# A change to a kernel

A Trainium2 kernel in Tile for eight cores. Each change is traced through the code before it is run; then its result is given, and at the end why.

## The inputs

From the reference program:

~~~python
kernel_name = 'mk_prb_d1_jaxref_r8_9a3f7e'
_drawn_inputs = setup_float32
def setup_float32(seed: int=0):
    np.random.seed(seed)
    _w = jnp.asarray
    def _L0_attn_setup():
        import jax, jax.numpy as jnp
        import numpy as np
        B, S, E, H = (4, 256, 128, 16)
        D = E // H
        def _split_heads(x):
            b, s, _ = x.shape
            return x.reshape(b, s, H, D).transpose(0, 2, 1, 3)
        key = jax.random.key(0)
        ks = jax.random.split(key, 6)
        scale = 1.0 / np.sqrt(E)
        return {'inputs': jax.random.normal(ks[0], (B, S, E), dtype=jnp.float32), 'Wq': jax.random.normal(ks[1], (E, E), dtype=jnp.float32) * scale, 'bq': jnp.zeros((E,), dtype=jnp.float32), 'Wk': jax.random.normal(ks[2], (E, E), dtype=jnp.float32) * scale, 'bk': jnp.zeros((E,), dtype=jnp.float32), 'Wv': jax.random.normal(ks[3], (E, E), dtype=jnp.float32) * scale, 'bv': jnp.zeros((E,), dtype=jnp.float32), 'Wo': jax.random.normal(ks[4], (E, E), dtype=jnp.float32) * scale, 'bo': jnp.zeros((E,), dtype=jnp.float32)}
    _L0_attn_in = _L0_attn_setup()
    def _L0_ffn_setup():
        import jax, jax.numpy as jnp
        import numpy as np
        TOP_K = 2
        key = jax.random.key(0)
        k0, k1, k2, k3, k4 = jax.random.split(key, 5)
        B, S, D, H, E = (4, 256, 128, 256, 8)
        x = jax.random.normal(k0, (B, S, D), dtype=jnp.float32)
        router_w = jax.random.normal(k1, (E, D), dtype=jnp.float32) * D ** (-0.5)
        w_gate = jax.random.normal(k2, (E, D, H), dtype=jnp.float32) * D ** (-0.5)
        w_up = jax.random.normal(k3, (E, D, H), dtype=jnp.float32) * D ** (-0.5)
        w_down = jax.random.normal(k4, (E, H, D), dtype=jnp.float32) * H ** (-0.5)
        return {'x': x, 'router_w': router_w, 'w_gate': w_gate, 'w_up': w_up, 'w_down': w_down}
    _L0_ffn_in = _L0_ffn_setup()
    _d = {'L0_attn_inputs': _L0_attn_in['inputs'], 'L0_attn_Wq': _L0_attn_in['Wq'], 'L0_attn_bq': _L0_attn_in['bq'], 'L0_attn_Wk': _L0_attn_in['Wk'], 'L0_attn_bk': _L0_attn_in['bk'], 'L0_attn_Wv': _L0_attn_in['Wv'], 'L0_attn_bv': _L0_attn_in['bv'], 'L0_attn_Wo': _L0_attn_in['Wo'], 'L0_attn_bo': _L0_attn_in['bo'], 'L0_ffn_router_w': _L0_ffn_in['router_w'], 'L0_ffn_w_gate': _L0_ffn_in['w_gate'], 'L0_ffn_w_up': _L0_ffn_in['w_up'], 'L0_ffn_w_down': _L0_ffn_in['w_down']}
    _x0 = _d['L0_attn_inputs']
    _d['L0_attn_inputs'] = jax.random.normal(jax.random.fold_in(jax.random.key(0), 1), (4, 1024, 128), dtype=_x0.dtype)
    del _x0
    return _d
def setup_float32(seed=0):
    import zlib
    import numpy as np
    out = dict(_drawn_inputs(seed))
    spreads = {'L0_attn_bq': (0.0, 0.8),
     'L0_attn_bk': (0.0, 0.8),
     'L0_attn_bv': (0.0, 0.1),
     'L0_attn_bo': (0.0, 0.1)}
    factors = {}
    for name, (base, spread) in spreads.items():
        noise = np.random.default_rng([zlib.crc32(name.encode()), seed]).standard_normal(out[name].shape)
        drawn = base * np.exp(spread * noise) if base else spread * noise
        out[name] = jnp.asarray(drawn.astype(out[name].dtype))
    for name, factor in factors.items():
        out[name] = (out[name] * factor).astype(out[name].dtype)
    return out
def setup_inputs():
    return {k: jnp.asarray(v).astype(jnp.bfloat16) for k, v in setup_float32(0).items()}
~~~

## The kernel

This version passes the check below.

~~~python
import concourse.bass as bass
from concourse import mybir
from concourse.libnrt import (
    PhysicalAddress,
    get_dma_mask_from_physical,
    logical_to_physical_core_id,
)
F32 = mybir.dt.float32
BF16 = mybir.dt.bfloat16
I32 = mybir.dt.int32
ALU = mybir.AluOpType
ACT = mybir.ActivationFunctionType
AX = mybir.AxisListType
SAFE_SCORE = 70.0
def input_shard_spec():
    return {"L0_attn_inputs": (("core_a", "core_b"), "hbm", None)}
def _constants(nc, cp):
    ident = cp.tile([128, 128], BF16, name="ident")
    nc.gpsimd.memset(ident[:], 1.0)
    nc.gpsimd.affine_select(
        out=ident[:], in_=ident[:], compare_op=ALU.is_equal, fill=0.0,
        base=0, pattern=[[-1, 128]], channel_multiplier=1,
    )
    scr = cp.tile([128, 2], F32, name="scr")
    nc.gpsimd.memset(scr[:], 1e-5)
    vext = cp.tile([128, 8, 16, 9], BF16, name="vext")
    nc.gpsimd.memset(vext[:, :, :, 8:9], 1.0)
    recv = cp.tile([128, 8, 512], BF16, name="recv")
    nc.gpsimd.memset(recv[:, 1:8].bitcast(F32), 0.0)
    xnTo = cp.tile([128, 512], BF16, name="xnTo")
    return ident, scr, vext, recv, xnTo
def kernel(tc, ins, outs):
    nc = tc.nc
    out = outs[0]
    x_in = ins["L0_attn_inputs"]
    Wq, Wk, Wv, Wo = (ins["L0_attn_" + n] for n in ("Wq", "Wk", "Wv", "Wo"))
    bq, bk, bv, bo = (ins["L0_attn_" + n] for n in ("bq", "bk", "bv", "bo"))
    rw, wg, wu, wd = (ins["L0_ffn_" + n] for n in ("router_w", "w_gate", "w_up", "w_down"))
    PE, DVE, POOL, SP, ACTE = (
        mybir.EngineType.PE,
        mybir.EngineType.DVE,
        mybir.EngineType.Pool,
        mybir.EngineType.SP,
        mybir.EngineType.Activation,
    )
    INV = 1.0 / (8.0**0.5)
    with (
        tc.sbuf_pool(name="const", bufs=1) as cp,
        tc.sbuf_pool(name="pp", bufs=3) as ppool,
        tc.sbuf_pool(name="hp", bufs=3) as hpool,
        tc.psum_pool(name="ps", bufs=1) as ps,
        tc.psum_pool(name="pw", bufs=1) as pw,
        tc.psum_pool(name="po", bufs=1) as po,
        tc.manual_schedule(),
        tc.collective(
            replica_groups=[list(range(8))],
            shared_outs=[(consts := _constants(nc, cp))[3][:], consts[4][:]], sems=4,
        ) as cc,
    ):
        ident, scr, vext, recv, xnTo = consts
        xs = cp.tile([128, 4, 128], BF16, name="xs")
        x_rows = x_in[0].rearrange("(p j) d -> p j d", j=4)
        nc.sync.dma_start(out=xs[:, 0:2], in_=x_rows[:, 0:2])
        nc.sync.dma_start(out=xs[:, 2:4], in_=x_rows[:, 2:4])
        wqk = cp.tile([128, 2, 128], BF16, name="wqk")
        wg_sb = cp.tile([128, 8, 256], BF16, name="wg_sb")
        nc.sync.dma_start(out=wg_sb[:, 0:4], in_=wg[0:4].rearrange("e d h -> d e h"))
        nc.sync.dma_start(out=wqk[:, 1], in_=Wk[:, :])
        nc.sync.dma_start(out=wqk[:, 0], in_=Wq[:, :])
        bqk = cp.tile([128, 2], BF16, name="bqk")
        nc.sync.dma_start(out=bqk[:, 0:1], in_=bq[:].unsqueeze(1))
        nc.sync.dma_start(out=bqk[:, 1:2], in_=bk[:].unsqueeze(1))
        nc.sync.dma_start(out=wg_sb[:, 4:8], in_=wg[4:8].rearrange("e d h -> d e h"))
        wvo = cp.tile([128, 2, 128], BF16, name="wvo")
        nc.sync.dma_start(out=wvo[:, 0], in_=Wv[:, :])
        bvo_bc = cp.tile([128, 2, 128], BF16, name="bvo_bc")
        nc.sync.dma_start(out=bvo_bc[:, 0], in_=bv[:].unsqueeze(0).to_broadcast([128, 128]))
        rw_sb = cp.tile([8, 128], BF16, name="rw_sb")
        nc.sync.dma_start(out=rw_sb[:], in_=rw[:, :])
        wu_sb = cp.tile([128, 8, 256], BF16, name="wu_sb")
        nc.sync.dma_start(out=bvo_bc[:, 1], in_=bo[:].unsqueeze(0).to_broadcast([128, 128]))
        wd_sb = cp.tile([128, 8, 2, 128], BF16, name="wd_sb")
        ones = cp.tile([128, 512], BF16, name="ones")
        nc.vector.memset(ones[:], 1.0)
        bcol = cp.tile([128, 2], F32, name="bcol")
        nc.scalar.activation(scr[:, 0:1], scr[:, 1:2], ACT.Sqrt)
        idv = ident[:].rearrange("p (g s d) -> p s g d", g=2, s=8)
        km = cp.tile([128, 8], F32, name="km")
        nc.vector.tensor_reduce(out=km[:], in_=idv, axis=AX.XY, op=ALU.add)
        kone = cp.tile([128, 9], F32, name="kone")
        nc.vector.tensor_reduce(out=kone[:, 0:8], in_=idv[:, :, :, 0], axis=AX.X, op=ALU.add)
        nc.vector.tensor_copy(out=kone[:, 8:9], in_=kone[:, 0:1])
        qm = cp.tile([128, 8], F32, name="qm")
        nc.vector.tensor_scalar(
            out=qm[:], in0=kone[:, 1:9], scalar1=-1.0, scalar2=1.0, op0=ALU.mult, op1=ALU.add
        )
        blk = cp.tile([128, 16], F32, name="blk")
        nc.vector.tensor_reduce(
            out=blk[:], in_=ident[:].rearrange("p (h d) -> p h d", d=8), axis=AX.X, op=ALU.add
        )
        warm = ps.tile([128, 2, 512], F32, name="warm", offset=8192)
        for i in range(64):
            nc.tensor.matmul(warm[:, i % 2, 0:64], lhsT=ones[:, 0:128], rhs=ones[:, 0:64], start=True, stop=True)
        stats = cp.tile([128, 4, 6], F32, name="stats")
        mv = cp.tile([128, 4, 2], F32, name="mv")
        rstd = cp.tile([128, 4], F32, name="rstd")
        std = cp.tile([128, 4], F32, name="std")
        xn = cp.tile([128, 4, 128], BF16, name="xn")
        xnTm = cp.tile([128, 512], BF16, name="xnTm")
        xnT = (xnTm, xnTo)
        def ln_stats(a, b):
            for j in range(a, b):
                nc.vector.bn_stats(out=stats[:, j], in_=xs[:, j])
            for j in range(a, b):
                nc.vector.bn_aggr(out=mv[:, j], in_=stats[:, j])
            nc.scalar.activation(std[:, a:b], mv[:, a:b, 1], ACT.Sqrt, bias=scr[:, 1:2])
        def ln_apply(j):
            nc.vector.tensor_scalar(
                out=xn[:, j], in0=xs[:, j], scalar1=mv[:, j, 0:1], scalar2=rstd[:, j : j + 1],
                op0=ALU.subtract, op1=ALU.mult,
            )
        qc = cp.tile([128, 512], BF16, name="qc")
        kc = cp.tile([128, 2, 512], BF16, name="kc")
        qT = cp.tile([128, 8, 512], BF16, name="qT")
        kT = cp.tile([128, 8, 2, 512], BF16, name="kT")
        sg = cp.tile([128, 16, 512], BF16, name="sg")
        def xtrans(js, pool, tag):
            tp = pool.tile([128, len(js), 128], BF16, name="tp", tag=tag)
            for i, j in enumerate(js):
                nc.tensor.transpose(tp[:, i], xn[:, j], ident[:])
            return tp
        def proj(i, h, pool, tag):
            w = pool.tile([128, 512], F32, name="w", tag=tag)
            nc.tensor.matmul(w[:], lhsT=wqk[:, i], rhs=xnT[h][:], start=True, stop=True)
            return w
        def gate_silu(c0, nc_, t0, nt, r):
            gp = ps.tile([128, nc_, nt], F32, name="gp", offset=4096 * r)
            for c in range(c0, c0 + nc_):
                nc.tensor.matmul(
                    gp[:, c - c0], lhsT=wg_sb[:, c // 2, (c % 2) * 128 : (c % 2 + 1) * 128],
                    rhs=xnTm[:, t0 : t0 + nt], start=True, stop=True,
                )
            nc.scalar.activation(sg[:, c0 : c0 + nc_, t0 : t0 + nt], gp[:], ACT.Silu)
        def kset(s, h):
            nc.gpsimd.tensor_scalar(
                out=kT[:, s, h], in0=kc[:, h], scalar1=km[:, s : s + 1], scalar2=kone[:, s + 1 : s + 2],
                op0=ALU.mult, op1=ALU.add,
            )
        def qset(s):
            nc.gpsimd.tensor_scalar(
                out=qT[:, s], in0=qc[:], scalar1=qm[:, s : s + 1], scalar2=0.0, op0=ALU.mult, op1=ALU.add
            )
        def bias(eng, dst, w, i):
            eng.tensor_scalar(out=dst, in0=w[:], scalar1=1.0, scalar2=bcol[:, i : i + 1], op0=ALU.mult, op1=ALU.add)
        def arms():
            for arm in tc.SwitchCoreId([POOL], n=128):
                base = arm.logical - arm.logical % 8
                yield arm, arm.logical % 8, [
                    logical_to_physical_core_id(base + k, arm.node_id_4) % 128 for k in range(8)
                ]
        def swap():
            for arm, r, phys in arms():
                to = PhysicalAddress.from_phys(phys[r ^ 1], node_id=arm.node_id_4)
                cc.remote_dma(
                    xnTo[:], xnTm[:], remote_sem=cc.sems[3], pid=to.pnc, routing_id=to.rid,
                    dma_engine_mask=get_dma_mask_from_physical(phys[r], phys[r ^ 1]),
                )
                cc.wait_entry_barrier(synchronizes=[recv[:], xnTo[:]])
                cc.wait_inc(
                    cc.sems[3], get_dma_mask_from_physical(phys[r ^ 1], phys[r]).bit_count(), acquire=[xnTo[:]]
                )
        def flat(t):
            return t[:].rearrange("p j t -> p (j t)")
        xmT = cp.tile([128, 4, 128], BF16, name="xmT")
        rwT = cp.tile([128, 8], BF16, name="rwT")
        lgc = cp.tile([128, 5, 8], F32, name="lgc")
        lg = cp.tile([128, 4, 8], F32, name="lg")
        mw = cp.tile([128, 4, 8], F32, name="mw")
        mx8 = cp.tile([128, 4, 8], F32, name="mx8")
        rep = cp.tile([128, 4, 8], F32, name="rep")
        sel = cp.tile([128, 4, 8], F32, name="sel")
        th = cp.tile([128, 4, 8], F32, name="th")
        gs = cp.tile([128, 4], F32, name="gs")
        gate = cp.tile([128, 4, 8], BF16, name="gate")
        am = cp.tile([128, 3], F32, name="am")
        pr = cp.tile([128, 1], F32, name="pr")
        bmax = cp.tile([1, 1], F32, name="bmax")
        okf = cp.tile([1, 1], I32, name="okf")
        def amax(i, src):
            nc.vector.tensor_reduce(
                out=am[:, i : i + 1], in_=src, axis=AX.X, op=ALU.max, apply_absolute_value=True
            )
        def match(j):
            nc.vector.match_replace(out=rep[:, j], in_to_replace=mx8[:, j], in_values=lg[:, j], imm_value=-3.0e38)
        ln_stats(0, 2)
        ln_stats(2, 4)
        nc.gpsimd.tensor_copy(out=bcol[:], in_=bqk[:])
        nc.scalar.activation(scr[:, 0:1], scr[:, 1:2], ACT.Silu)
        nc.vector.reciprocal(rstd[:, 0:2], std[:, 0:2])
        ln_apply(0)
        ln_apply(1)
        nc.vector.reciprocal(rstd[:, 2:4], std[:, 2:4])
        ta = xtrans((0, 1), pw, "w")
        ln_apply(2)
        nc.vector.tensor_copy(out=xnTm[:, 0:256], in_=flat(ta))
        ln_apply(3)
        gate_silu(0, 4, 0, 256, 1)
        tb = xtrans((2, 3), po, "o")
        gate_silu(4, 4, 0, 256, 2)
        nc.vector.tensor_copy(out=xnTm[:, 256:512], in_=flat(tb))
        swap()
        gate_silu(0, 4, 256, 256, 0)
        ko = proj(1, 0, po, "o")
        cq = proj(0, 0, pw, "w")
        bias(nc.vector, kc[:, 0], ko, 1)
        bias(nc.vector, qc[:], cq, 0)
        gate_silu(4, 4, 256, 256, 1)
        nc.scalar.dma_start(out=wu_sb[:], in_=wu[:].rearrange("e d h -> d e h"))
        gate_silu(8, 2, 0, 512, 2)
        ko = proj(1, 1, po, "o")
        tr = pw.tile([128, 5, 128], BF16, name="tr", tag="w")
        for j in range(4):
            nc.tensor.transpose(tr[:, j], xs[:, j], ident[:])
        nc.tensor.transpose(tr[:, 4, 0:8], rw_sb[:], ident[0:8, 0:8])
        gate_silu(10, 2, 0, 512, 0)
        nc.scalar.dma_start(out=wd_sb[:], in_=wd[:].rearrange("e (c p) d -> p e c d", p=128))
        bias(nc.vector, kc[:, 1], ko, 1)
        nc.vector.tensor_copy(out=xmT[:], in_=tr[:, 0:4])
        nc.vector.tensor_copy(out=rwT[:], in_=tr[:, 4, 0:8])
        w = pw.tile([128, 5, 8], F32, name="w", tag="w")
        for j in range(4):
            nc.tensor.matmul(w[:, j], lhsT=xmT[:, j], rhs=rwT[:], start=True, stop=True)
        nc.tensor.matmul(w[:, 4], lhsT=ones[:, 0:128], rhs=rwT[:], start=True, stop=True)
        amax(0, qc[:])
        amax(1, kc[:, 0])
        nc.vector.tensor_copy(out=lgc[:], in_=w[:])
        amax(2, kc[:, 1])
        nc.vector.tensor_tensor(
            out=mw[:], in0=mv[:, :, 0].unsqueeze(2).to_broadcast([128, 4, 8]),
            in1=lgc[:, 4].unsqueeze(1).to_broadcast([128, 4, 8]), op=ALU.mult,
        )
        nc.vector.scalar_tensor_tensor(
            out=pr[:], in0=am[:, 1:2], scalar=am[:, 2:3], in1=am[:, 0:1], op0=ALU.max, op1=ALU.mult
        )
        nc.vector.tensor_tensor(out=lg[:], in0=lgc[:, 0:4], in1=mw[:], op=ALU.subtract)
        nc.scalar.dma_start(out=wvo[:, 1], in_=Wo[:, :])
        gate_silu(12, 2, 0, 512, 1)
        gate_silu(14, 2, 0, 512, 2)
        kset(0, 0)
        qset(0)
        kset(1, 0)
        qset(1)
        kset(0, 1)
        kset(1, 1)
        for s in range(2, 8):
            kset(s, 0)
            qset(s)
            kset(s, 1)
        def churn(at, n):
            nc.tensor.matmul(
                at[:, 0:n], lhsT=ones[:, 0:128], rhs=ones[:, 0:n], start=True, stop=True, skip_group_check=True
            )
        def vproj(h):
            w = (po if h else pw).tile([128, 512], F32, name="w", tag="o" if h else "w")
            if not h:
                for _ in range(3):
                    churn(w, 512)
            for j in range(4):
                nc.tensor.matmul(
                    w[:, j * 128 : (j + 1) * 128], lhsT=xnT[h][:, j * 128 : (j + 1) * 128], rhs=wvo[:, 0],
                    start=True, stop=True,
                )
            return w
        vw = [vproj(0)]
        bd_ps = po.tile([1, 16], F32, name="bd_ps", tag="o")
        nc.tensor.matmul(bd_ps[:], lhsT=pr[:], rhs=blk[:], start=True, stop=True)
        nc.vector.tensor_tensor(
            out=lg[:], in0=lg[:], in1=rstd[:].unsqueeze(2).to_broadcast([128, 4, 8]), op=ALU.mult
        )
        nc.vector.reduce_max(out=bmax[:], in_=bd_ps[:], axis=AX.X)
        nc.vector.tensor_scalar(out=okf[:], in0=bmax[:], scalar1=SAFE_SCORE / INV, scalar2=None, op0=ALU.is_le)
        def vbias(h, w):
            nc.vector.tensor_tensor(
                out=vext[:, 4 * h : 4 * h + 4, :, 0:8],
                in0=w[:].rearrange("p (b h d) -> p b h d", h=16, d=8),
                in1=bvo_bc[:, 0].rearrange("p (h d) -> p h d", d=8).unsqueeze(1).to_broadcast([128, 4, 16, 8]),
                op=ALU.add,
            )
        gT = cp.tile([8, 512], BF16, name="gT")
        gD = nc.dram_tensor("gD", [8, 512], BF16)
        gB = cp.tile([128, 8, 512], BF16, name="gB")
        xge = cp.tile([128, 8, 512], BF16, name="xge")
        xbo = cp.tile([128, 4, 128], F32, name="xbo")
        def gate_bc():
            w = pw.tile([128, 512], F32, name="w", tag="w")
            churn(w, 512)
            w = w[0:8]
            for j in range(4):
                nc.tensor.matmul(
                    w[:, j * 128 : (j + 1) * 128], lhsT=gate[:, j], rhs=ident[:], start=True, stop=True
                )
            nc.vector.tensor_copy(out=gT[:], in_=w)
            nc.sync.dma_start(out=gD[:], in_=gT[:])
            for e in range(0, 8, 4):
                nc.sync.dma_start(
                    out=gB[:, e : e + 4], in_=gD[e : e + 4].unsqueeze(0).to_broadcast([128, 4, 512])
                )
            nc.gpsimd.tensor_tensor(
                out=xbo[:], in0=xs[:], in1=bvo_bc[:, 1].unsqueeze(1).to_broadcast([128, 4, 128]), op=ALU.add
            )
        def scale_x(e):
            nc.vector.tensor_tensor(out=xge[:, e], in0=gB[:, e], in1=xnTm[:], op=ALU.mult)
        hT = cp.tile([128, 16, 512], BF16, name="hT")
        def up(c, n=0):
            w = pw.tile([128, 512], F32, name="w", tag="w")
            for _ in range(n):
                churn(w, 512)
            nc.tensor.matmul(
                w[:], lhsT=wu_sb[:, c // 2, (c % 2) * 128 : (c % 2 + 1) * 128],
                rhs=xnTm[:] if c < NPLAIN else xge[:, c // 2], start=True, stop=True,
            )
            nc.vector.tensor_tensor(out=hT[:, c], in0=sg[:, c], in1=w[:], op=ALU.mult)
        def scale_h(c):
            nc.gpsimd.tensor_tensor(out=hT[:, c], in0=hT[:, c], in1=gB[:, c // 2], op=ALU.mult)
        res = cp.tile([128, 4, 128], F32, name="res")
        accs = {}
        def down_mm(out, j, c, start, stop):
            nc.tensor.matmul(
                out, lhsT=hT[:, c, j * 128 : (j + 1) * 128], rhs=wd_sb[:, c // 2, c % 2],
                start=start, stop=stop, skip_group_check=True,
            )
        def down(hf, j, c, start=False, stop=False):
            if start:
                accs[hf] = pw.tile([128, 2, 128], F32, name="acc", tag="w")
            down_mm(accs[hf][:, j % 2], j, c, start, stop)
            if stop:
                nc.vector.tensor_tensor(
                    out=res[:, 2 * hf : 2 * hf + 2], in0=accs[hf][:], in1=xbo[:, 2 * hf : 2 * hf + 2], op=ALU.add
                )
        def down_o(c):
            down_mm(o_ps[0][:, 288:416], 0, c, False, False)
        def down_o_end():
            nc.vector.tensor_tensor(out=xbo[:, 0], in0=o_ps[0][:, 288:416], in1=xbo[:, 0], op=ALU.add)
        nc.scalar.activation(scr[:, 0:1], scr[:, 1:2], ACT.Exp)
        nc.scalar.activation(th[:], lg[:], ACT.Tanh, scale=0.5)
        NPLAIN = 5
        vw.append(vproj(1))
        vbias(0, vw[0])
        pieces = [(slice(0, 2), slice(0, 128)), (slice(2, 4), slice(0, 64)), (slice(2, 4), slice(64, 128))]
        sizes = [256, 128, 128]
        pairs = [(p, s, kb) for p in range(3) for s in range(8) for kb in range(8)]
        steps = []
        while pairs:
            n = (2 if len(steps) % 2 or len(pairs) == 4 else 4) * 256 // sizes[pairs[0][0]]
            steps.append(pairs[:n])
            pairs = pairs[n:]
        NS = len(steps)
        def place(k):
            w = [i * sizes[p] for i, (p, *_) in enumerate(steps[k])]
            n = (w[-1] + 512) // 512
            return [tuple((g * n + c // 512, c % 512) for g in range(2)) for c in w], 2 * n
        o_ps = {}
        outb = cp.tile([128, 4, 128], BF16, name="outb")
        at = cp.tile([128, 4, 16, 8], BF16, name="at")
        atT = cp.tile([128, 4, 128], BF16, name="atT")
        def scores(k, st=None):
            at, nb = place(k)
            st = st or ps.tile([128, nb, 512], F32, name="st", offset=8192 if k % 2 else 0)
            for (p, s, kb), ats in zip(steps[k], at):
                tiles, rows = pieces[p]
                for g, (u, c) in enumerate(ats):
                    nc.tensor.matmul(
                        st[:, u, c : c + sizes[p]].rearrange("p (j r) -> p j r", j=2),
                        lhsT=kT[64 * g : 64 * g + 64, s, kb // 4, (kb % 4) * 128 : (kb % 4 + 1) * 128],
                        rhs=qT[64 * g : 64 * g + 64, s].rearrange("p (j r) -> p j r", j=4)[:, tiles, rows],
                        start=True, stop=True,
                    )
            return st
        ahead_st = [scores(0), scores(1)]
        ok = nc.values_load(okf[0:1, 0:1], engines=[PE, DVE], min_val=0, max_val=1)
        with tc.If(ok == 0, preferred_fallthrough_block=False):
            for j in range(4):
                nm = hpool.tile([128, 8, 2, 64], BF16, name="nm")
                nc.vector.memset(nm[:], 0.0)
                for h in range(16):
                    g, s = divmod(h, 8)
                    r = 8 * ((s + 1) % 8)
                    sc = ahead_st[0][:, 2 * (h % 2) : 2 * (h % 2) + 2]
                    for kk in range(2):
                        nc.tensor.matmul(
                            sc[:, kk],
                            lhsT=qT[64 * g : 64 * g + 64, s, j * 128 : (j + 1) * 128],
                            rhs=kT[64 * g : 64 * g + 64, s, kk],
                            start=True, stop=True,
                        )
                    nc.vector.tensor_reduce(
                        out=nm[:, s, g, r : r + 1], in_=sc, axis=AX.XY, op=ALU.max, negate=True,
                    )
                nt = ahead_st[1][:, 0].bitcast(BF16).rearrange("p (s t) -> p s t", s=8)
                for s in range(8):
                    nc.tensor.transpose(nt[:, s], nm[:, s].rearrange("p g c -> p (g c)"), ident[:])
                nc.vector.tensor_tensor(
                    out=qT[:, :, j * 128 : (j + 1) * 128], in0=qT[:, :, j * 128 : (j + 1) * 128],
                    in1=nt, op=ALU.add,
                )
            for k, st in enumerate(ahead_st):
                scores(k, st)
        def pvmul(pair, pts):
            p, s, kb = pair
            nj, j0 = sizes[p] // 128, (0, 2, 3)[p]
            fresh = p not in o_ps
            if fresh:
                o_ps[p] = po.tile([128, 512], F32, name="o_ps", tag="o")
            o4 = o_ps[p][:, 0 : 144 * nj].rearrange("p (j h d) -> p j h d", j=nj, h=16)
            for g in range(2):
                h = 8 * g + s
                for j in range(nj):
                    nc.tensor.matmul(
                        o4[:, j, h], lhsT=pts[g][:, j * 128 : (j + 1) * 128], rhs=vext[:, kb, h],
                        start=fresh, stop=(s == 7 and kb == 7 and g == 1 and j == nj - 1),
                        skip_group_check=True,
                    )
                    fresh = False
            if s % 2 and kb == 7:
                o = o_ps[p][:, 0 : 144 * nj].rearrange("p (x f t d) -> p x f t d", f=4, t=2, d=9)[:, :, s // 2]
                a = at[:, j0 : j0 + nj].rearrange("p j h d -> p (j h d)").rearrange(
                    "p (x f t d) -> p x f t d", f=4, t=2, d=8
                )[:, :, s // 2]
                rl = hpool.tile([128, 2 * nj, 2, 1], F32, name="rl")
                nc.vector.reciprocal(rl[:], o[:, :, :, 8:9])
                nc.vector.tensor_tensor(
                    out=a, in0=o[:, :, :, 0:8], in1=rl[:].to_broadcast([128, 2 * nj, 2, 8]), op=ALU.mult
                )
                if p == 0 and s == 7:
                    down_o_end()
        def attr(p):
            j0, nj = (0, 2, 3)[p], sizes[p] // 128
            atp = pw.tile([128, nj, 128], BF16, name="atp", tag="w")
            for j in range(nj):
                nc.tensor.transpose(atp[:, j], at[:, j0 + j].rearrange("p h d -> p (h d)"), ident[:])
            nc.vector.tensor_copy(out=atT[:, j0 : j0 + nj], in_=atp[:])
        def finish(p):
            tiles, rows = pieces[p]
            q0, n = (0, 256, 384)[p], sizes[p] // 2
            aT = atT[:].rearrange("p j t -> p (j t)")
            w = pw.tile([128, 2, 128], F32, name="w", tag="w")
            for j in range(2):
                nc.tensor.matmul(
                    w[rows, j], lhsT=aT[:, q0 + j * n : q0 + (j + 1) * n], rhs=wvo[:, 1], start=True, stop=True
                )
            nc.vector.tensor_tensor(out=outb[rows, tiles], in0=w[rows], in1=res[rows, tiles], op=ALU.add)
        rhl = cp.tile([128, 2, 2, 128], BF16, name="rhl")
        def split():
            nc.vector.tensor_copy(out=rhl[:, 0], in_=res[:, 2:4])
            nc.vector.tensor_tensor(out=rhl[:, 1], in0=res[:, 2:4], in1=rhl[:, 0], op=ALU.subtract)
        def finish_base():
            rows = pieces[2][1]
            last = [ps.tile([128, 128], F32, name="last", offset=4096 + 2048 * j) for j in range(2)]
            for j in range(2):
                for i in range(2):
                    nc.tensor.matmul(
                        last[j][rows], lhsT=ident[:, rows], rhs=rhl[:, i, j], start=i == 0, stop=False
                    )
            return last
        def finish_last(last):
            rows = pieces[2][1]
            aT = atT[:].rearrange("p j t -> p (j t)")
            for j in range(2):
                nc.tensor.matmul(
                    last[j][rows], lhsT=aT[:, 384 + j * 64 : 448 + j * 64], rhs=wvo[:, 1],
                    start=False, stop=True,
                )
            nc.vector.tensor_copy(out=outb[rows, 2], in_=last[0][rows])
            nc.scalar.copy(out=outb[rows, 3], in_=last[1][rows])
        ov = out[:].rearrange("b (h p j) d -> p (b h) (j d)", h=2, p=128, j=4)
        def gather(p):
            tiles, rows = pieces[p]
            cols = slice(tiles.start * 128, tiles.stop * 128)
            mine = outb[:].rearrange("p j d -> p (j d)")[rows, cols]
            nc.sync.dma_start(out=ov[rows, 0, cols], in_=mine)
            for arm, r, phys in arms():
                masks = [get_dma_mask_from_physical(phys[k], phys[0]) for k in range(8)]
                if r == 0:
                    cc.wait_inc(
                        cc.sems[p], sum(m.bit_count() for m in masks[1:]), acquire=[recv[rows, :, cols]]
                    )
                else:
                    to = PhysicalAddress.from_phys(phys[0], node_id=arm.node_id_4)
                    cc.remote_dma(
                        recv[rows, r, cols], mine,
                        remote_sem=cc.sems[p], pid=to.pnc, routing_id=to.rid, dma_engine_mask=masks[r],
                    )
            cuts = (64, 112, 128) if p == 2 else (rows.start, rows.stop)
            for lo, hi in zip(cuts, cuts[1:]):
                nc.sync.dma_start(out=ov[lo:hi, 1:8, cols], in_=recv[lo:hi, 1:8, cols])
        def gates():
            for j in range(4):
                nc.vector.max(out=mx8[:, j], in_=lg[:, j])
            nc.vector.memset(mx8[:, :, 2:8], 3.0e38)
            for j in range(4):
                match(j)
            nc.vector.tensor_scalar(out=th[:], in0=th[:], scalar1=1.0, scalar2=0.5, op0=ALU.add, op1=ALU.mult)
            nc.vector.tensor_tensor(out=sel[:], in0=rep[:], in1=lg[:], op=ALU.not_equal)
            vbias(1, vw[1])
            nc.vector.tensor_tensor(out=th[:], in0=th[:], in1=sel[:], op=ALU.mult)
            nc.vector.reduce_sum(out=gs[:], in_=th[:], axis=AX.X)
            nc.vector.tensor_scalar_add(gs[:], gs[:], 1e-10)
            nc.vector.reciprocal(gs[:], gs[:])
            nc.vector.tensor_tensor(
                out=gate[:], in0=th[:], in1=gs[:].unsqueeze(2).to_broadcast([128, 4, 8]), op=ALU.mult
            )
        def idle(*ns):
            w = pw.tile([128, 512], F32, name="w", tag="w")
            for n in ns:
                churn(w, n)
        late = {
            0: [(up, 0, 4)],
            1: [(idle, 512)],
            2: [(gate_bc,)],
            3: [(up, 1)],
            4: [(up, 2)],
            5: [(up, 3)],
            6: [(up, 4)],
            7: [(idle, 384)],
            8: [(scale_x, 2), (scale_x, 3), (up, 5)],
            9: [(scale_h, c) for c in range(NPLAIN)] + [(up, 6)],
            10: [(scale_x, e) for e in range(4, 8)] + [(idle, 384)],
            15: [(idle, 384)],
        }
        for c, k in zip(range(7, 16), (11, 12, 13, 14, 16, 17, 18, 19, 20)):
            late[k] = [(up, c)]
        ahead = (6, 7, 8, 9, 10, 0, 1, 2)
        early = {13 + i: [(down_o, c)] for i, c in enumerate(ahead)}
        side = []
        for hf in range(2):
            units = [(j, c) for c in range(16) for j in (2 * hf, 2 * hf + 1) if j or c not in ahead]
            side += [(down, hf, j, c, i == 0, i == len(units) - 1) for i, (j, c) in enumerate(units)]
            side += [(split,)] * hf + ["next", (attr, hf), "next", (finish, hf), (gather, hf), "next"]
        def run(items, budget):
            while items and budget > 0:
                it = items.pop(0)
                if it == "next":
                    return
                it[0](*it[1:])
                budget -= it[0] is down
        gates()
        todo = []
        for k in range(NS):
            st = ahead_st[k]
            where, n = place(k)
            pt = ppool.tile([128, n, 512], BF16, name="pt", tag="p%d" % (k % 2))
            nc.scalar.activation(pt[:], st[:, 0:n], ACT.Exp, scale=INV)
            if 1 <= k < NS - 1:
                ahead_st.append(scores(k + 1))
            for f, *a in early.get(k, []):
                f(*a)
            while todo:
                pair, pts = todo.pop(0)
                pvmul(pair, pts)
                if pair[1] % 2 and pair[2] == 7:
                    break
            for pair, w in zip(steps[k], where):
                todo.append((pair, [pt[:, u, c : c + sizes[pair[0]]] for u, c in w]))
            for f, *a in late.get(k, []):
                f(*a)
            if k == NS - 2:
                base = finish_base()
            if k >= 21:
                if k < NS - 2 and (not side or type(side[0]) is not tuple or side[0][0] is not down):
                    idle(512)
                run(side, 3 if k % 2 else 5)
        assert not side
        for pair, pts in todo:
            pvmul(pair, pts)
        attr(2)
        finish_last(base)
        gather(2)
~~~

## The check

Each version is built for the chip and then run in the instruction-level simulator with its race detector on. The run must end, and the outputs must be finite and agree with the reference within bounds. A version can fail by a data race, a semaphore race, a deadlock, NaN or inf, wrong values, a read of memory that it has not written, or a refusal by the build. The simulator fills memory that was never written with NaN and refuses most reads of bytes that still belong to an earlier tile. Tile gives a tile its slot at its first write; tiles of one tag take their slots in the order in which the code first writes them, while other ready work may be reordered; a deadlock over slots is found when the kernel is built.

## Change 1, to the kernel above

~~~diff
--- before.py
+++ after.py
@@ -123,7 +123,7 @@
         kc = cp.tile([128, 2, 512], BF16, name="kc")
         qT = cp.tile([128, 8, 512], BF16, name="qT")
         kT = cp.tile([128, 8, 2, 512], BF16, name="kT")
-        sg = cp.tile([128, 16, 512], BF16, name="sg")
+        tg = cp.tile([128, 16, 512], F32, name="tg")
         def xtrans(js, pool, tag):
             tp = pool.tile([128, len(js), 128], BF16, name="tp", tag=tag)
             for i, j in enumerate(js):
@@ -133,14 +133,15 @@
             w = pool.tile([128, 512], F32, name="w", tag=tag)
             nc.tensor.matmul(w[:], lhsT=wqk[:, i], rhs=xnT[h][:], start=True, stop=True)
             return w
-        def gate_silu(c0, nc_, t0, nt, r):
+        def wgate(c):
+            return wg_sb[:, c // 2, (c % 2) * 128 : (c % 2 + 1) * 128]
+        def gate_tanh(c0, nc_, t0, nt, r):
             gp = ps.tile([128, nc_, nt], F32, name="gp", offset=4096 * r)
             for c in range(c0, c0 + nc_):
                 nc.tensor.matmul(
-                    gp[:, c - c0], lhsT=wg_sb[:, c // 2, (c % 2) * 128 : (c % 2 + 1) * 128],
-                    rhs=xnTm[:, t0 : t0 + nt], start=True, stop=True,
-                )
-            nc.scalar.activation(sg[:, c0 : c0 + nc_, t0 : t0 + nt], gp[:], ACT.Silu)
+                    gp[:, c - c0], lhsT=wgate(c), rhs=xnTm[:, t0 : t0 + nt], start=True, stop=True,
+                )
+            nc.scalar.activation(tg[:, c0 : c0 + nc_, t0 : t0 + nt], gp[:], ACT.Tanh, scale=0.5)
         def kset(s, h):
             nc.gpsimd.tensor_scalar(
                 out=kT[:, s, h], in0=kc[:, h], scalar1=km[:, s : s + 1], scalar2=kone[:, s + 1 : s + 2],
@@ -150,8 +151,11 @@
             nc.gpsimd.tensor_scalar(
                 out=qT[:, s], in0=qc[:], scalar1=qm[:, s : s + 1], scalar2=0.0, op0=ALU.mult, op1=ALU.add
             )
-        def bias(eng, dst, w, i):
-            eng.tensor_scalar(out=dst, in0=w[:], scalar1=1.0, scalar2=bcol[:, i : i + 1], op0=ALU.mult, op1=ALU.add)
+        def bias(dst, w, i, a):
+            nc.vector.tensor_scalar(
+                out=dst, in0=w[:], scalar1=bcol[:, i : i + 1], scalar2=0.0, op0=ALU.add, op1=ALU.abs_max,
+                accum_out=am[:, a : a + 1],
+            )
         def arms():
             for arm in tc.SwitchCoreId([POOL], n=128):
                 base = arm.logical - arm.logical % 8
@@ -186,16 +190,12 @@
         pr = cp.tile([128, 1], F32, name="pr")
         bmax = cp.tile([1, 1], F32, name="bmax")
         okf = cp.tile([1, 1], I32, name="okf")
-        def amax(i, src):
-            nc.vector.tensor_reduce(
-                out=am[:, i : i + 1], in_=src, axis=AX.X, op=ALU.max, apply_absolute_value=True
-            )
         def match(j):
             nc.vector.match_replace(out=rep[:, j], in_to_replace=mx8[:, j], in_values=lg[:, j], imm_value=-3.0e38)
         ln_stats(0, 2)
         ln_stats(2, 4)
         nc.gpsimd.tensor_copy(out=bcol[:], in_=bqk[:])
-        nc.scalar.activation(scr[:, 0:1], scr[:, 1:2], ACT.Silu)
+        nc.scalar.activation(scr[:, 0:1], scr[:, 1:2], ACT.Exp)
         nc.vector.reciprocal(rstd[:, 0:2], std[:, 0:2])
         ln_apply(0)
         ln_apply(1)
@@ -204,48 +204,39 @@
         ln_apply(2)
         nc.vector.tensor_copy(out=xnTm[:, 0:256], in_=flat(ta))
         ln_apply(3)
-        gate_silu(0, 4, 0, 256, 1)
+        gate_tanh(0, 4, 0, 256, 1)
         tb = xtrans((2, 3), po, "o")
-        gate_silu(4, 4, 0, 256, 2)
+        gate_tanh(4, 4, 0, 256, 2)
         nc.vector.tensor_copy(out=xnTm[:, 256:512], in_=flat(tb))
         swap()
-        gate_silu(0, 4, 256, 256, 0)
+        gate_tanh(0, 4, 256, 256, 0)
         ko = proj(1, 0, po, "o")
         cq = proj(0, 0, pw, "w")
-        bias(nc.vector, kc[:, 0], ko, 1)
-        bias(nc.vector, qc[:], cq, 0)
-        gate_silu(4, 4, 256, 256, 1)
+        bias(kc[:, 0], ko, 1, 1)
+        bias(qc[:], cq, 0, 0)
+        gate_tanh(4, 4, 256, 256, 1)
         nc.scalar.dma_start(out=wu_sb[:], in_=wu[:].rearrange("e d h -> d e h"))
-        gate_silu(8, 2, 0, 512, 2)
+        gate_tanh(8, 2, 0, 512, 2)
         ko = proj(1, 1, po, "o")
         tr = pw.tile([128, 5, 128], BF16, name="tr", tag="w")
         for j in range(4):
             nc.tensor.transpose(tr[:, j], xs[:, j], ident[:])
         nc.tensor.transpose(tr[:, 4, 0:8], rw_sb[:], ident[0:8, 0:8])
-        gate_silu(10, 2, 0, 512, 0)
+        gate_tanh(10, 2, 0, 512, 0)
         nc.scalar.dma_start(out=wd_sb[:], in_=wd[:].rearrange("e (c p) d -> p e c d", p=128))
-        bias(nc.vector, kc[:, 1], ko, 1)
+        bias(kc[:, 1], ko, 1, 2)
         nc.vector.tensor_copy(out=xmT[:], in_=tr[:, 0:4])
         nc.vector.tensor_copy(out=rwT[:], in_=tr[:, 4, 0:8])
         w = pw.tile([128, 5, 8], F32, name="w", tag="w")
         for j in range(4):
             nc.tensor.matmul(w[:, j], lhsT=xmT[:, j], rhs=rwT[:], start=True, stop=True)
         nc.tensor.matmul(w[:, 4], lhsT=ones[:, 0:128], rhs=rwT[:], start=True, stop=True)
-        amax(0, qc[:])
-        amax(1, kc[:, 0])
-        nc.vector.tensor_copy(out=lgc[:], in_=w[:])
-        amax(2, kc[:, 1])
-        nc.vector.tensor_tensor(
-            out=mw[:], in0=mv[:, :, 0].unsqueeze(2).to_broadcast([128, 4, 8]),
-            in1=lgc[:, 4].unsqueeze(1).to_broadcast([128, 4, 8]), op=ALU.mult,
-        )
         nc.vector.scalar_tensor_tensor(
             out=pr[:], in0=am[:, 1:2], scalar=am[:, 2:3], in1=am[:, 0:1], op0=ALU.max, op1=ALU.mult
         )
-        nc.vector.tensor_tensor(out=lg[:], in0=lgc[:, 0:4], in1=mw[:], op=ALU.subtract)
         nc.scalar.dma_start(out=wvo[:, 1], in_=Wo[:, :])
-        gate_silu(12, 2, 0, 512, 1)
-        gate_silu(14, 2, 0, 512, 2)
+        gate_tanh(12, 2, 0, 512, 1)
+        gate_tanh(14, 2, 0, 512, 2)
         kset(0, 0)
         qset(0)
         kset(1, 0)
@@ -274,11 +265,18 @@
         vw = [vproj(0)]
         bd_ps = po.tile([1, 16], F32, name="bd_ps", tag="o")
         nc.tensor.matmul(bd_ps[:], lhsT=pr[:], rhs=blk[:], start=True, stop=True)
+        nc.vector.reduce_max(out=bmax[:], in_=bd_ps[:], axis=AX.X)
+        nc.vector.tensor_scalar(out=okf[:], in0=bmax[:], scalar1=SAFE_SCORE / INV, scalar2=None, op0=ALU.is_le)
+        nc.vector.tensor_copy(out=lgc[:], in_=w[:])
+        nc.vector.tensor_tensor(
+            out=mw[:], in0=mv[:, :, 0].unsqueeze(2).to_broadcast([128, 4, 8]),
+            in1=lgc[:, 4].unsqueeze(1).to_broadcast([128, 4, 8]), op=ALU.mult,
+        )
+        nc.vector.tensor_tensor(out=lg[:], in0=lgc[:, 0:4], in1=mw[:], op=ALU.subtract)
         nc.vector.tensor_tensor(
             out=lg[:], in0=lg[:], in1=rstd[:].unsqueeze(2).to_broadcast([128, 4, 8]), op=ALU.mult
         )
-        nc.vector.reduce_max(out=bmax[:], in_=bd_ps[:], axis=AX.X)
-        nc.vector.tensor_scalar(out=okf[:], in0=bmax[:], scalar1=SAFE_SCORE / INV, scalar2=None, op0=ALU.is_le)
+        nc.scalar.activation(th[:], lg[:], ACT.Tanh, scale=0.5)
         def vbias(h, w):
             nc.vector.tensor_tensor(
                 out=vext[:, 4 * h : 4 * h + 4, :, 0:8],
@@ -311,17 +309,21 @@
         def scale_x(e):
             nc.vector.tensor_tensor(out=xge[:, e], in0=gB[:, e], in1=xnTm[:], op=ALU.mult)
         hT = cp.tile([128, 16, 512], BF16, name="hT")
-        def up(c, n=0):
+        def gm(c, n=0):
             w = pw.tile([128, 512], F32, name="w", tag="w")
             for _ in range(n):
                 churn(w, 512)
+            nc.tensor.matmul(w[:], lhsT=wgate(c), rhs=xnTm[:], start=True, stop=True)
+            nc.vector.scalar_tensor_tensor(
+                out=hT[:, c], in0=tg[:, c], scalar=1.0, in1=w[:], op0=ALU.add, op1=ALU.mult
+            )
+        def up(c):
+            w = pw.tile([128, 512], F32, name="w", tag="w")
             nc.tensor.matmul(
-                w[:], lhsT=wu_sb[:, c // 2, (c % 2) * 128 : (c % 2 + 1) * 128],
-                rhs=xnTm[:] if c < NPLAIN else xge[:, c // 2], start=True, stop=True,
-            )
-            nc.vector.tensor_tensor(out=hT[:, c], in0=sg[:, c], in1=w[:], op=ALU.mult)
-        def scale_h(c):
-            nc.gpsimd.tensor_tensor(out=hT[:, c], in0=hT[:, c], in1=gB[:, c // 2], op=ALU.mult)
+                w[:], lhsT=wu_sb[:, c // 2, (c % 2) * 128 : (c % 2 + 1) * 128], rhs=xge[:, c // 2],
+                start=True, stop=True,
+            )
+            nc.vector.tensor_tensor(out=hT[:, c], in0=hT[:, c], in1=w[:], op=ALU.mult)
         res = cp.tile([128, 4, 128], F32, name="res")
         accs = {}
         def down_mm(out, j, c, start, stop):
@@ -341,9 +343,6 @@
             down_mm(o_ps[0][:, 288:416], 0, c, False, False)
         def down_o_end():
             nc.vector.tensor_tensor(out=xbo[:, 0], in0=o_ps[0][:, 288:416], in1=xbo[:, 0], op=ALU.add)
-        nc.scalar.activation(scr[:, 0:1], scr[:, 1:2], ACT.Exp)
-        nc.scalar.activation(th[:], lg[:], ACT.Tanh, scale=0.5)
-        NPLAIN = 5
         vw.append(vproj(1))
         vbias(0, vw[0])
         pieces = [(slice(0, 2), slice(0, 128)), (slice(2, 4), slice(0, 64)), (slice(2, 4), slice(64, 128))]
@@ -504,7 +503,7 @@
             vbias(1, vw[1])
             nc.vector.tensor_tensor(out=th[:], in0=th[:], in1=sel[:], op=ALU.mult)
             nc.vector.reduce_sum(out=gs[:], in_=th[:], axis=AX.X)
-            nc.vector.tensor_scalar_add(gs[:], gs[:], 1e-10)
+            nc.vector.tensor_scalar(out=gs[:], in0=gs[:], scalar1=1e-10, scalar2=2.0, op0=ALU.add, op1=ALU.mult)
             nc.vector.reciprocal(gs[:], gs[:])
             nc.vector.tensor_tensor(
                 out=gate[:], in0=th[:], in1=gs[:].unsqueeze(2).to_broadcast([128, 4, 8]), op=ALU.mult
@@ -513,24 +512,28 @@
             w = pw.tile([128, 512], F32, name="w", tag="w")
             for n in ns:
                 churn(w, n)
-        late = {
-            0: [(up, 0, 4)],
-            1: [(idle, 512)],
-            2: [(gate_bc,)],
-            3: [(up, 1)],
-            4: [(up, 2)],
-            5: [(up, 3)],
-            6: [(up, 4)],
-            7: [(idle, 384)],
-            8: [(scale_x, 2), (scale_x, 3), (up, 5)],
-            9: [(scale_h, c) for c in range(NPLAIN)] + [(up, 6)],
-            10: [(scale_x, e) for e in range(4, 8)] + [(idle, 384)],
-            15: [(idle, 384)],
-        }
-        for c, k in zip(range(7, 16), (11, 12, 13, 14, 16, 17, 18, 19, 20)):
-            late[k] = [(up, c)]
-        ahead = (6, 7, 8, 9, 10, 0, 1, 2)
-        early = {13 + i: [(down_o, c)] for i, c in enumerate(ahead)}
+        late = {0: [(gm, 0, 4)], 1: [(gm, 1)], 2: [(gate_bc,)]}
+        early = {}
+        units = [(gm, 2), (gm, 3), (gm, 4), (gm, 5)] + [(scale_x, 0), (scale_x, 1)]
+        for c in range(16):
+            if c % 2 == 0 and 2 <= c // 2 + 1 < 8:
+                units.append((scale_x, c // 2 + 1))
+            units.append((up, c))
+            if c + 6 < 16:
+                units.append((gm, c + 6))
+        k = 3
+        while units:
+            for d in (early, late)[k % 2 :]:
+                got = d.setdefault(k, [])
+                while units:
+                    got.append(units.pop(0))
+                    if got[-1][0] is not scale_x:
+                        break
+            k += 1
+        print("rounds end", k)
+        ahead = range(8)
+        for i, c in enumerate(ahead):
+            early.setdefault(14 + i, []).append((down_o, c))
         side = []
         for hf in range(2):
             units = [(j, c) for c in range(16) for j in (2 * hf, 2 * hf + 1) if j or c not in ahead]
@@ -543,6 +546,7 @@
                     return
                 it[0](*it[1:])
                 budget -= it[0] is down
+        FIRST = 24
         gates()
         todo = []
         for k in range(NS):
@@ -565,10 +569,10 @@
                 f(*a)
             if k == NS - 2:
                 base = finish_base()
-            if k >= 21:
+            if k >= FIRST:
                 if k < NS - 2 and (not side or type(side[0]) is not tuple or side[0][0] is not down):
                     idle(512)
-                run(side, 3 if k % 2 else 5)
+                run(side, 4 if k % 2 else 6)
         assert not side
         for pair, pts in todo:
             pvmul(pair, pts)
~~~

### Trace

1. The diff in order.
 - `sg` (BF16, 16 KiB per partition) becomes `tg` (F32, 32 KiB).
 - `gate_silu` becomes `gate_tanh`, with the same `gp` tiles at `4096 * r` in `ps`.
 - `bias` gains `op1=ALU.abs_max` and `accum_out=am[:, a : a + 1]`; `amax` goes.
 - The early table warm-up is now `Exp`.
 - The `lgc`, `mw` and `lg` block moves from before `pr` to after `vproj(0)`, `bd_ps`, `reduce_max` and `okf`. It touches the logits tile `w`, which is `pw` tag "w".
 - `th` Tanh moves up, and the later `Exp` load is removed.
 - `up` is split into `gm` and `up`; `scale_h` and `NPLAIN` go.
 - `gs` is doubled.
 - `late`, `early` and `ahead` are rebuilt; `FIRST = 24`, with budgets 4 and 6.

2. Space. `tg` adds 16 KiB. The large tiles are `tg` 32, `kT` 16, `hT` 16, and `qT`, `recv`, `gB`, `xge` at 8 each, which is 96 KiB. `wg_sb`, `wu_sb` and `wd_sb` add 12, the `pt` tags 12 + 6, `nm` 6, and the rest under 30. The sum is about 160 KiB against roughly 208 KiB usable, so there is room.

3. Gate algebra. `gm` writes `(tg + 1) * w`, with `tg = tanh(g/2)` and `w = g`, which is twice silu. Then `scalar1=1e-10, scalar2=2.0, op0=ALU.add, op1=ALU.mult` doubles the sum before the reciprocal, so `gate` carries one half. Every `up(c)` now reads `xge[:, c // 2]`, scaled by that gate. The factors cancel. `gm` has one PSUM input (`w`) and one SBUF input (`tg`), which VectorE takes.

4. Schedule by hand. `units` holds 4 leading `gm`, 16 `up` and 10 more `gm`, so 30 units besides the `scale_x` entries. An odd k takes one (late only) and an even k takes two.
 - First trips: k=3 gives `gm 2`; k=4 gives `gm 3`, `gm 4`; k=5 gives `gm 5`; k=6 gives `scale_x 0`, `scale_x 1`, `scale_x 1` again and `up 0`, then `gm 6`. The repeat comes from c=0 with `c // 2 + 1 = 1`, and rewrites the same values.
 - Three units per pair of steps make ten pairs, k=3 to 22, and `k` ends at 23. `FIRST = 24` lies beyond, so no `gm` or `up` asks for tag "w" while an `acc` is open.

5. Does `down_o(7)` at k=21 come after `up 7` and before `down_o_end`? `up 7` is unit index 18, hence k=15. The p=0 pairs go 4, 2, 4, ..., and 11·4 + 10·2 = 64 pairs end with k=20. Their last `pvmul` runs at k=21, inside `while todo`, which follows the `early` loop. The order holds.

6. Does `side` drain? The remaining 128 pairs go 4 and 8 per step from k=21, and NS is 43. The first half has 8 + 16 = 24 downs: 6, 4, 6, 4 at k=24 to 27, four at k=28, then "next". `attr` falls at k=29, `finish` and `gather` at k=30. The 32 downs of the second half go 4, 6, 4, 6, 4, 6, 2 over k=31 to 37; `split` is at 37, `attr` at 38, `finish` and `gather` at 39. `finish_base` at k=41 comes after `split`, and `assert not side` holds.

7. `bias`: `scalar1=bcol, scalar2=0.0, op0=ALU.add, op1=ALU.abs_max, accum_out=am[...]`. If `op1` also acts on each element, `kc` and `qc` would receive absolute values and the scores would be wrong. If with `accum_out` it only folds, `out` stays signed. The Trainium skill does not say which form this builder call takes, so the line remains an open risk. `am` columns: a=1, 0, 2 are all written before `pr` reads `am[:, 0:3]`.

8. Is anything alive in tag "w" of `pw` when the next tile is first written? The pool is `tc.psum_pool(name="pw", bufs=1)`, so one slot. The first tiles in order are `ta`, `cq`, `tr`, then `w = pw.tile([128, 5, 8], F32, name="w", tag="w")`, then the tile of `vproj(0)`. For the first three, the reading lines precede the next tile's first write: `xnTm[:, 0:256]` reads `ta`, `bias(qc[:], cq, 0, 0)` reads `cq`, and the `xmT` and `rwT` copies read `tr`. For the logits tile the reader was `nc.vector.tensor_copy(out=lgc[:], in_=w[:])`, placed ahead of `vproj(0)`. After the change it stands after `vw = [vproj(0)]`. The `w` inside `vproj` is local, so the moved line still reads the logits tile, not the projection.

9. Follow that order.
 - PE: five logits matmuls into `w`; the last two `gate_tanh` groups; `vproj(0)`, whose first write is `churn(w, 512)` and needs the slot; then `matmul(bd_ps[:], lhsT=pr[:], ...)`.
 - DVE: `pr`; `reduce_max(out=bmax[:], in_=bd_ps[:])`; `okf`; then the `lgc` copy.
 - The `churn` needs the slot released, and release needs the last reader of the logits tile, the `lgc` copy.
 - The copy stands behind `reduce_max`, which needs the `bd_ps` matmul.
 - That matmul stands behind `churn` on PE.
 The cycle is churn → lgc copy → reduce_max → bd matmul → churn.

10. Could reordering break it? The `lgc` copy by itself needs only the five logits matmuls, so a scheduler free to lift it above `reduce_max` would free the slot. The kernel, though, runs under `tc.manual_schedule()`, and its finely placed `late` and `early` lists rely on the written order. The Trainium skill states that VectorE's queue is strict FIFO and that TensorE matmuls start and complete in program order, with only weight loads pulled ahead. Once issued in the written order, neither queue can pass its blocked head. Nor can `bd_ps` go around: its own slot, `po` tag "o", is free after `bias(kc[:, 1], ko, 1, 2)`, but its place on PE is behind `vproj(0)`.

11. The other moved reads. `th` Tanh reads `lg` after the `rstd` product. `bmax` and `okf` are still written before `values_load`. The `po` chain `bd_ps` → `vproj(1)` has `reduce_max` between them. `vw[0]` is read by `vbias(0, vw[0])` before `gm(0)` takes tag "w". Only the logits tile is held across its successor.

12. Weighing. The slot cycle of step 9 is complete in the written order and is met while the kernel is built, before any value of step 7 could be compared. What remains uncertain is whether the scheduler would lift the `lgc` copy; the manual schedule speaks against it. The forecast is a deadlock over the single `pw` slot, with wrong values from `abs_max` as the lesser possibility.

Verdict before the run: it deadlocks (chance of passing: 10 in 100).

### Result

The version deadlocked.

~~~text
concourse.bass_interp.DeadlockException: Deadlock detected!
Tile w_626 (needed by I-627, InstMatmult from kernel.py::251) is waiting for a slot of tag 'w' (without tag= or offset=, a tile's tag is its name) of pool 'pw' (bufs=1); all of that tag's slots are held by w_586.
If the tiles on a line above must be live at the same time, raise bufs= for their tag or give some of them another tag.
Core 0, ins I-628, InstMatmult from kernel.py::251 deadlocked waiting for instruction I-627, InstMatmult from kernel.py::251 to start in instruction I-628
Core 0, ins I-629, InstMatmult from kernel.py::251 deadlocked waiting for instruction I-628, InstMatmult from kernel.py::251 to start in instruction I-629
Core 0, ins I-630, InstMatmult from kernel.py::260 deadlocked waiting for instruction I-629, InstMatmult from kernel.py::251 to start in instruction I-630
Core 0, ins I-631, InstMatmult from kernel.py::260 deadlocked waiting for instruction I-629, InstMatmult from kernel.py::251 to start in instruction I-631
Core 0, ins I-631, InstMatmult from kernel.py::260 deadlocked waiting for instruction I-630, InstMatmult from kernel.py::260 to start in instruction I-631
Core 0, ins I-632, InstMatmult from kernel.py::260 deadlocked waiting for instruction I-630, InstMatmult from kernel.py::260 to start in instruction I-632
Core 0, ins I-633, InstMatmult from kernel.py::260 deadlocked waiting for instruction I-630, InstMatmult from kernels/tile_own_c
~~~

## Trying a fix

Step 9 found this cycle. `w_626`, needed by `I-627`, is the tile of `vproj(0)` at its first `churn`; the holder `w_586` is the logits tile. The fix must put its last reader, the `lgc` copy, ahead of `vproj(0)`. The message is cut after line 260.

~~~diff
--- before.py
+++ after.py
@@ -235,4 +235,5 @@
             out=pr[:], in0=am[:, 1:2], scalar=am[:, 2:3], in1=am[:, 0:1], op0=ALU.max, op1=ALU.mult
         )
+        nc.vector.tensor_copy(out=lgc[:], in_=w[:])
         nc.scalar.dma_start(out=wvo[:, 1], in_=Wo[:, :])
         gate_tanh(12, 2, 0, 512, 1)
@@ -268,5 +269,4 @@
         nc.vector.reduce_max(out=bmax[:], in_=bd_ps[:], axis=AX.X)
         nc.vector.tensor_scalar(out=okf[:], in0=bmax[:], scalar1=SAFE_SCORE / INV, scalar2=None, op0=ALU.is_le)
-        nc.vector.tensor_copy(out=lgc[:], in_=w[:])
         nc.vector.tensor_tensor(
             out=mw[:], in0=mv[:, :, 0].unsqueeze(2).to_broadcast([128, 4, 8]),
~~~

The copy now needs only the five logits matmuls, which precede `churn` on PE, so the slot is freed without `bd_ps`. `mw`, `lg` and `th` still follow it, and no space or count changes. The deadlock hid the values: `abs_max` with `accum_out` in `bias` may alter `kc` and `qc`, or the accumulator may not fold as intended. That is the main remaining risk; the later slot order recounts cleanly. Chance of passing: 74 in 100.

The patched version stopped with an error in the simulator.

~~~text
concourse.bass_interp.WorkerFailure: Worker process crashed during simulation: 1 (exit code 1), 2 (exit code 1), 3 (exit code 1), 4 (exit code 1), 5 (exit code 1), 6 (exit code 1), 7 (exit code 1), 8 (exit code 1)
Worker 1 raised NotImplementedError: DVE TensorScalarPtr wait:S[Pool_88]>=6 out=[dt.bfloat16@kc_233_set:[[1024, 128], [1, 512]], dt.float32@am_248_set+1:[[3, 128], [1, 1]]] in=[dt.float32@w_553_set:[[512, 128], [1, 512]], dt.float32@bcol_150_set+1:[[2, 128], [1, 1]], 0] op0=AluOpType.add reverse0=False op1=AluOpType.abs_max reverse1=False apply_transpose=False is_tensor_scalar_addr=False is_scalar_tensor_tensor=False is_tensor_tensor_scan=False negate_second_output=False  update:S[DVE_88]++1 layer=timed_kernel: abs_max has no VectorE implementation on trn2 (neuron-cc rejects it); use GpSimd
(The other workers' errors are in this exception's `raised`, and on stderr.)
~~~

### A second try, on top of the first

The run got past the slot deadlock, so the first fault is gone and one that it hid now shows. Worker 1 names the first call, `bias(kc[:, 0], ko, 1, 1)`: outputs `kc_233` and `am_248` at column 1, inputs `w_553` and `bcol_150` at column 1, with `abs_max` as `op1`. That operation has no VectorE implementation on trn2. The change set this off when it folded `amax` into `bias`; all three calls share the line, for `am` columns 1, 0 and 2. The message offers GpSimd, but `in0` is a PSUM tile, which the Trainium skill's PSUM page bars from that engine. The repair needs a signed biased output plus a separate absolute maximum. Putting the earlier `tensor_reduce` inside `bias` mends all three calls and writes every column before `pr`.

~~~diff
--- before.py
+++ after.py
@@ -154,6 +154,8 @@
         def bias(dst, w, i, a):
             nc.vector.tensor_scalar(
-                out=dst, in0=w[:], scalar1=bcol[:, i : i + 1], scalar2=0.0, op0=ALU.add, op1=ALU.abs_max,
-                accum_out=am[:, a : a + 1],
+                out=dst, in0=w[:], scalar1=1.0, scalar2=bcol[:, i : i + 1], op0=ALU.mult, op1=ALU.add
+            )
+            nc.vector.tensor_reduce(
+                out=am[:, a : a + 1], in_=dst, axis=AX.X, op=ALU.max, apply_absolute_value=True
             )
         def arms():
~~~

Both instructions take the operand forms that the passing kernel used, so VectorE can run them and `kc` and `qc` keep their signs. The reductions need only `dst`, so they add no slot dependence and no memory. `ko` and `cq` are still released by the first instruction. The remaining risk is a value or ordering fault in the rebuilt `gm` and `up` rounds, which no run has yet reached; the recount gives each `up` its gate product first. Chance of passing: 86 in 100.

The patched version passed the check.

The run confirms that both patches together pass the check; the patched version was not run on a chip. They cure the slot cycle and the unsupported operation. Given up is part of the change: the `lgc` copy stands before `vproj(0)` again, and the maxima are three separate `tensor_reduce` passes. The first try's "must put" is too strong: by the code, placing the copy just ahead of `reduce_max` would also break the cycle. No run tested that.

## Why change 1 failed

A one-slot tag gives its slot to the next tile only after the last use of the tile that holds it, and VectorE, like TensorE's matmuls, runs in issue order, which under `tc.manual_schedule()` is the written order. The code and the first message give the slot rule; the Trainium skill's PSUM page gives the queue order. Before change 1 the `lgc` copy stood ahead of `vproj(0)` and of `reduce_max`, so it depended on nothing written behind the churn.

The second fault has its own rule: an ALU operation must exist on the engine that is asked to run it. The error text gives this for `abs_max` on trn2's VectorE. Before the change the absolute value came from `tensor_reduce` with `op=ALU.max` and `apply_absolute_value=True`, a form that the passing kernel already ran.

On a chip. The build stops while the instructions are being ordered, so no program exists and nothing reaches a chip.

The trace in hindsight. Steps 8 and 9 decided the first result: one slot, the logits reader moved behind `vproj(0)`, and the four-link ring. Step 10's doubt, whether the `lgc` copy would be lifted above `reduce_max`, is settled by the stop: it was not.

Step 1 is false in one detail: `lgc` and `mw` stood before `pr`, but the `lg` subtraction stood after it. The fault does not turn on this.

Step 4 is false in "`scale_x 0`, `scale_x 1`, `scale_x 1` again": only c=0, with `c // 2 + 1 = 1`, could add a repeat, and the guard `2 <= c // 2 + 1` excludes 1, so there is none.

Step 7 was right to doubt the `abs_max` line but asked only what it would compute. The second run stopped on it before any value was compared, because VectorE has no such operation. Whether `out` would have stayed signed was therefore never tested.

To carry over. When a change moves the last reader of a tile past the first write of the tile that is to take its slot (with one slot, the next tile of the tag), check whether anything that reader needs or queues behind depends on that first write or on work queued behind it. When it also brings in a new ALU operation, check first that the chosen engine has it, and then what it computes.
